# A change to a kernel

A Trainium2 kernel in raw Bass. Each change is traced through the code before it is run; then its result is given, and at the end why.

## The inputs

From the reference program:

~~~python
kernel_name = 'mk_gps_d2_gnn_r16_a771d1'
~~~

The reference program's inputs, by name, type and shape:

~~~text
x: float32 [625, 1024]
src: int32 [20000]
dst: int32 [20000]
edge_type_8: int32 [20000]
L0_gnn_weight: float32 [8, 1024, 1024]
L0_gnn_root: float32 [1024, 1024]
L0_gnn_bias: float32 [1024]
L0_gnn_w_gate: float32 [2048, 1024]
L0_gnn_b_gate: float32 [1024]
L0_mix_Wq: float32 [1024, 1024]
L0_mix_bq: float32 [1024]
L0_mix_Wk: float32 [1024, 1024]
L0_mix_bk: float32 [1024]
L0_mix_Wv: float32 [1024, 1024]
L0_mix_bv: float32 [1024]
L0_mix_Wo: float32 [1024, 1024]
L0_mix_bo: float32 [1024]
L0_ffn_q_nw: float32 [255, 1024]
L0_ffn_q_nb: float32 [255]
L0_ffn_q_w1: float32 [256, 1024, 16]
L0_ffn_q_b1: float32 [256, 16]
L0_ffn_q_w2: float32 [256, 16, 1024]
L0_ffn_q_b2: float32 [256, 1024]
L0_ffn_k_nw: float32 [255, 1024]
L0_ffn_k_nb: float32 [255]
L0_ffn_k_w1: float32 [256, 1024, 16]
L0_ffn_k_b1: float32 [256, 16]
L0_ffn_k_w2: float32 [256, 16, 1024]
L0_ffn_k_b2: float32 [256, 1024]
L0_ffn_v_nw: float32 [255, 1024]
L0_ffn_v_nb: float32 [255]
L0_ffn_v_w1: float32 [256, 1024, 16]
L0_ffn_v_b1: float32 [256, 16]
L0_ffn_v_w2: float32 [256, 16, 1024]
L0_ffn_v_b2: float32 [256, 1024]
L0_ffn_f_nw: float32 [255, 1024]
L0_ffn_f_nb: float32 [255]
L0_ffn_f_w1: float32 [256, 1024, 16]
L0_ffn_f_b1: float32 [256, 16]
L0_ffn_f_w2: float32 [256, 16, 1024]
L0_ffn_f_b2: float32 [256, 1024]
L1_gnn_W: float32 [1024, 1024]
L1_gnn_b: float32 [1024]
L1_mix_Wq: float32 [1024, 1024]
L1_mix_bq: float32 [1024]
L1_mix_Wk: float32 [1024, 1024]
L1_mix_bk: float32 [1024]
L1_mix_Wv: float32 [1024, 1024]
L1_mix_bv: float32 [1024]
L1_mix_Wo: float32 [1024, 1024]
L1_mix_bo: float32 [1024]
L1_ffn_index_b: int32 [128]
L1_ffn_index_t: int32 [128]
L1_ffn_sw1: float32 [512, 1024]
L1_ffn_sb1: float32 [512]
L1_ffn_sw2: float32 [512, 1024]
L1_ffn_sb2: float32 [512]
L1_ffn_sw3: float32 [1024, 512]
L1_ffn_sb3: float32 [1024]
L1_ffn_s_ln_g: float32 [512]
L1_ffn_s_ln_b: float32 [512]
L1_ffn_sg_w: float32 [1, 1024]
L1_ffn_sg_b: float32 [1]
L1_ffn_eg_w: float32 [8, 1024]
L1_ffn_eg_b: float32 [8]
L1_ffn_exp_bias: float32 [8]
L1_ffn_ew1: float32 [8, 512, 1024]
L1_ffn_eb1: float32 [8, 512]
L1_ffn_ew2: float32 [8, 512, 1024]
L1_ffn_eb2: float32 [8, 512]
L1_ffn_ew3: float32 [8, 1024, 512]
L1_ffn_eb3: float32 [8, 1024]
L1_ffn_sel_ln_g: float32 [512]
L1_ffn_sel_ln_b: float32 [512]
~~~

## The kernel

This version passes the check below. Parts that the changes do not touch are left out, as marked.

~~~python
from contextlib import ExitStack
import numpy as np
import concourse.bass as bass
from concourse import mybir
F32 = mybir.dt.float32
BF16 = mybir.dt.bfloat16
F32R = mybir.dt.float32r
I32 = mybir.dt.int32
U32 = mybir.dt.uint32
U16 = mybir.dt.uint16
F16 = mybir.dt.float16
ALU = mybir.AluOpType
# ... lines 13 to 18 left out
NC2 = 2 * HC
D = 1024
P = 128
KC = D // P
# ... lines 23 to 33 left out
STEPS = GROUPS + NT - 1
# ... lines 35 to 38 left out
EXPERTS = 8
HID = 512
HK = HID // P
RING = 8
PAIRS = 4
# ... lines 44 to 93 left out
    at = BESIDE.index((name, m))
# ... lines 95 to 101 left out
AT, SLOT, JOB = {}, [], {}
def _job(name, i, slot):
    AT[name, i] = len(SLOT)
# ... lines 105 to 141 left out
def uses(n, slot):
    return SLOT[:n].count(slot)
STAGES = (["adj", "rank_q", "passed_q", "rank_k", "passed_k", "found_q",
           "rank_v", "passed_v", "found_k", "found_v", "y", "rank_f", "passed_f", "found_f", "x_ffn0",
           "x_mixed1", "gather", "sh", "onehot", "hot"]
          + [f"z{e}" for e in range(EXPERTS)])
def output_job(f, step):
    for part, (first, last) in enumerate(RUNS[f]):
# ... lines 150 to 153 left out
FRONT = ["k0", "v0", "q0", "root"]
FRONT_ORDER = [(_n, _m) for _n in FRONT for _m in range(KC)]
DENSE = ["gcn", "k1", "v1", "q1", "o1", "shared"]
HIGH_ORDER = ([("gcn", 0), ("gcn", 1)] + [b for _m in range(2, KC) for b in (("gcn", _m), ("k1", _m - 2))]
# ... lines 158 to 163 stand in the diff
    def __init__(self, n=0):
        self.n = n
        self.turn = 0
        self.rounds = 0
    def next(self, by=1):
        self.n += by
        return self.now()
    def now(self):
        return self.turn + self.n if not isinstance(self.turn, int) else self.n + self.turn
    def before(self, n):
        had = uses(n, SLOT[n])
        return had if isinstance(self.rounds, int) else self.rounds + had
    def enter(self, i, per):
        self.turn = i * per
        self.rounds = i * (per // PAIRS)
    def leave(self, turns_left, per):
        self.turn = 0
        self.rounds = 0
        self.n += turns_left * per
def gps_kernel(nc, x_tok, xT, wts, tree_w, tree_b2, tree_tab, edges, cols, mix_rows, tree, ident_rows, gate_cols, gate_rows, eb12, eb3,
               sel_rows, idx_rows, idx_cols, out, chunks, n_pieces):
    piece_total = sum(n_pieces.values()) + 4 * 2 * STEPS
    dense_first = n_pieces["first"] + n_pieces["nodes_f"] + 4 * 2 * STEPS
    ctx = ExitStack()
    with ctx:
# ... lines 189 to 192 left out
        def rounded_view(name, of, n, skip=0):
            return nc.alloc_sbuf_tensor_at(name, [P, n], F32R, offset=at_byte[of] + 4 * skip)
        def sem(name):
            return ctx.enter_context(nc.semaphore(name))
# ... lines 197 to 200 left out
        big = sb("big", [P, 7, 5120])
        ring = [sb(f"ring{i}", [P, 1024]) for i in range(RING)]
# ... lines 203 to 261 left out
        def parts_view(name, high, low, past=0):
            return [rounded_view(f"{name}_{n}", "big", KC * NC2 + 2, 5120 * b + skip)[:]
                    for n, b, skip in (("high", high, 0), ("low", low, past))]
        def blocks_of(part):
            return part[:, 0:KC * NC2].rearrange("p (k n) -> p k n", k=KC)
        high_slot = [rounded_view(f"high_{t}", t, 1024)[:] for t in ("tmp_a", "tmp_b")]
        dense_slot = {(b, i): rounded_view(f"dense_{b}_{i}", "big", 1024, 5120 * b + past + 1024 * i)[:]
                      for b, past in ((2, 0), (5, NT * KC)) for i in range(5)}
        front_slot = [rounded_view(f"front_{i}", "big", 1024, 5120 * 4 + at)[:] for i, at in enumerate(
            [6400 + 1024 * i for i in range(6)] + [13280, 1024, 2048])]
        def high_of(name, m):
# ... lines 273 to 279 left out
                return dense_slot[2, 2 + m % 3]
            if name in ("gcn", "root"):
                return high_slot[m % 2]
            if name == "k1":
                return dense_slot[(5, m) if m < 5 else (2, m - 5)]
# ... lines 285 to 290 stand in the diff
        sums_parts = parts_view("sums", 4, 3)
        normed_parts = parts_view("normed", 0, 6, NT * KC)
        heads_parts = parts_view("heads", 3, 4)
        mean_high, mean_low = (blocks_of(m) for m in mean_parts)
        query_parts = parts_view("query", 6, 5)
        key_parts = parts_view("keys", 3, 4)
        value_parts = [rounded_view("values_high", "ring0", NT * D)[0:T, :], rounded_view("values_low", "big", NT * D)[0:T, :]]
        value_high, value_low = (x.rearrange("p (t d) -> p t d", t=NT) for x in value_parts)
        weight_parts = [rounded_view(f"weights_{n}", "big", NT * NC2 + 2, 5120 * b)[0:T, :]
                        for n, b in (("high", 3), ("low", 4))]
        def weights_turned(part):
            return part[:, 0:NT * NC2].rearrange("p (k n) -> p k n", k=NT)
        rel_rows = rounded_view("rel_round", "asum", NT * NC2 + 2)
        rel_round = rel_rows[0:T, :]
        ones_round = rounded_view("ones_round", "big", P, 5120 * 4 + 15200)[:]
        x_low = rounded_view("x_low", "big", 5 * D, 5120 * 3)[0:T, :].rearrange("p (t d) -> p t d", t=NT)
        x_high_rows = rounded_view("x_high", "big", 5 * D, 5120 * 4 + 7832)[:].rearrange("p (t d) -> p t d", t=NT)
# ... lines 308 to 339 left out
        piece_in = [sem(f"piece_in{i}") for i in range(RING)]
        pieces_used = sem("pieces_used")
        product_ready = sem("product_ready")
        psum_free = [sem(f"psum_free{i}") for i in range(PAIRS)]
# ... lines 344 to 407 left out
        front_x_low = sem("front_x_low")
        front_high = sem("front_high")
        front_low = sem("front_low")
        dense_high = sem("dense_high")
# ... lines 412 to 417 stand in the diff
        query_high = sem("query_high")
        values_high = sem("values_high")
        values_low = sem("values_low")
        weights_turned_high = sem("weights_turned_high")
# ... lines 422 to 443 left out
        shared = sb("hid_plan_heads", [P, 1024])
# ... lines 445 to 521 left out
        moe_x = big[:, 3, 3072:4096].rearrange("p (k m) -> p k m", k=KC)
# ... lines 523 to 533 left out
        zT = big[:, 4, 0:512].rearrange("p (k m) -> p k m", k=HK)
# ... lines 535 to 543 left out
        def await_taken(eng, n):
            for s in range(PAIRS):
                if uses(n, s):
                    eng.wait_ge(psum_free[s], uses(n, s))
        def await_one(eng, n):
            eng.wait_ge(psum_free[SLOT[n]], uses(n, SLOT[n]) + 1)
        block = ctx.enter_context(nc.Block())
        @block.sync
        def _(sp):
# ... lines 553 to 558 left out
            def load_piece(src, turn=0):
                at = n[0]
                if at >= RING:
                    sp.wait_ge(pieces_used, turn * RING + (at + 1 - RING))
                sp.dma_start(ring[at % RING][:], src).then_inc(piece_in[at % RING], 16)
# ... lines 564 to 604 left out
            for k in range(KC):
                await_one(sp, JOB["scat"] + k)
# ... lines 607 to 609 left out
        def _(pool):
# ... lines 611 to 635 left out
            for name, m in BESIDE:
                for n in packs_beside(name, m):
                    if n % SHARE == SHARE - 1:
                        continue
                    if n >= 3:
                        pool.wait_ge(product_ready, AT["pack", n - 3] + 1)
# ... lines 642 to 645 left out
                if (name, m) == ("root", ROOTS):
                    pool.wait_ge(xn_rows_spilled, 16)
                    pool.wait_ge(product_ready, AT["o0", KC - 1] + 1)
# ... lines 649 to 666 left out
            for n in range((R + 1) * KC):
                r, m = divmod(n, KC)
                pool.wait_ge(high_ready, n + 1)
                pool.tensor_tensor(low_slot[m], ring[m][:], high_slot[m % 2].bitcast(F32),
                                   ALU.subtract).then_inc(low_ready, 1)
                if r == 0 and m >= 3:
                    t = m - 3
                    pool.wait_ge(product_ready, AT["agg0", KC - 1] + 1)
                    pool.wait_ge(x_high_ready, t + 1)
                    pool.tensor_tensor(x_low[:, t, :], tok(3)[:, t, :], x_high[:, t, :].bitcast(F32),
                                       ALU.subtract).then_inc(x_low_ready, 1)
# ... lines 678 to 696 left out
                if m == KC - 1 and r + 1 < R:
                    pool.wait_ge(heavy_low_ready, r + 1)
                    pool.wait_ge(product_ready, AT[f"agg{r}", KC - 1] + 1)
# ... lines 700 to 706 left out
            def weights_low(name, m):
                pool.wait_ge(dense_high, HIGH_ORDER.index((name, m)) + 1)
                pool.tensor_tensor(low_slot[m], ring[m][:], high_of(name, m).bitcast(F32),
                                   ALU.subtract).then_inc(dense_low, 1)
            def heads_rest(hp):
                pool.wait_ge(heads_high, hp + 1)
                pool.tensor_tensor(blocks_of(heads_parts[1])[:, hp, :], B2[:, hp, :],
                                   blocks_of(heads_parts[0])[:, hp, :].bitcast(F32),
                                   ALU.subtract).then_inc(heads_low, 1)
# ... lines 716 to 721 left out
            def gather_sorted(f, after=None):
                fi = "qkvf".index(f)
                for t in range(NT):
                    if after:
                        await_one(pool, output_job(*after(t)))
# ... lines 727 to 730 left out
            def gather_b2(f, after=None):
                fi = "qkvf".index(f)
                for t in range(NT):
                    if after:
                        await_one(pool, output_job(*after(t)))
# ... lines 736 to 739 left out
            def store_rows(f, after=None):
                for t in range(NT):
                    if after:
                        await_one(pool, output_job(*after(t)))
                    await_one(pool, output_job(f, GROUPS - 1 + t))
# ... lines 745 to 747 left out
            def rows_back_in(f, at, after=None):
                for t in range(NT):
                    if after:
                        await_one(pool, output_job(*after(t)))
# ... lines 752 to 758 left out
            await_one(pool, JOB["ln1_in4"])
# ... lines 760 to 782 left out
            for t in range(NT):
                pool.wait_ge(values_high, t + 1)
                pool.tensor_tensor(value_low[:, t, :], tok(0)[:, t, :], value_high[:, t, :].bitcast(F32),
                                   ALU.subtract).then_inc(values_low, 1)
# ... lines 787 to 790 left out
            await_one(pool, output_job("f", 12))
# ... lines 792 to 804 left out
            for name, m in IN_TURN[KC + AHEAD:2 * KC + AHEAD]:
                weights_low(name, m)
            pool.wait_ge(product_ready, AT["o1", KC - 1] + 1)
            for dst, src in pick_loads:
                pool.dma_start(dst, src).then_inc(picks_in, 16)
# ... lines 810 to 815 stand in the diff
        @block.tensor
        def _(pe):
            job = Count()
            piece = Count()
            held = [0]
            def mm(o, lhsT, rhs, start, stop, inc=None):
                ins = pe.matmul(o, lhsT, rhs, start=start, stop=stop)
                if inc is not None:
                    ins.then_inc(inc, 1)
                elif held[0]:
                    ins.then_inc(pieces_used, held[0])
                    held[0] = 0
                return ins
            def begin(n=None):
                n = job.n if n is None else n
                if uses(n, SLOT[n]):
                    pe.wait_ge(psum_free[SLOT[n]], job.before(n))
                return ps[SLOT[n]]
            def taken_all():
                await_taken(pe, job.n)
            def next_piece():
                n = piece.n
                pe.wait_ge(piece_in[n % RING], piece.turn * (16 // RING) + 16 * (n // RING + 1))
                piece.next()
                return ring[n % RING]
# ... lines 841 to 869 left out
            def split_rows(high, parts, wait, of_input=None, between=()):
                slot = piece.n % RING
                next_piece()
                low = low_slot[slot]
# ... lines 874 to 922 left out
            def dense_tokens(name, layer, bias):
                high, low = normed_parts if layer else mean_parts
                for t in range(NT):
                    acc = begin()
                    for k in range(KC):
# ... lines 928 to 934 left out
                        of = high_of(name, k)
# ... lines 936 to 983 left out
            def norm(name, src, b):
                for t in range(3):
                    rows_of(src, t)
                for t in range(NT):
                    await_one(pe, JOB[f"{name}_in{t}"])
# ... lines 989 to 1007 left out
            def mix(layer):
# ... lines 1009 to 1018 left out
                for m in range(KC + 1):
# ... lines 1020 to 1023 left out
                    if m:
                        hp = m - 1
                        await_one(pe, JOB[f"kv{layer}"] + hp)
                        await_one(pe, JOB[f"q{layer}_{hp}"])
# ... lines 1028 to 1032 left out
                if layer == 0:
                    await_one(pe, JOB[f"apply0_{KC - 1}"])
# ... lines 1035 to 1054 left out
            for r in range(R):
# ... lines 1056 to 1062 left out
                else:
# ... lines 1064 to 1068 left out
                    for m in range(KC):
                        of = slice(P * m, P * (m + 1))
# ... lines 1071 to 1174 left out
            def tree_steps(f, part=0):
# ... lines 1176 to 1187 left out
                def output(parity, behind):
                    n = job.n - behind
                    pe.wait_ge(psum_free[SLOT[n]], job.before(n) + 1)
# ... lines 1191 to 1266 left out
            for t in range(NT):
                await_one(pe, JOB["scores"] + t)
# ... lines 1269 to 1321 left out
            for t in range(NT):
                await_one(pe, JOB[f"ln2_in{t}"])
# ... lines 1324 to 1342 left out
            for m in range(KC):
                dense_rows("gcn", m, sums_parts, None if m else lambda k: await_one(pe, JOB["agg_l1"] + k))
# ... lines 1345 to 1347 left out
            for m in range(KC):
                dense_rows("shared", m, normed_parts)
            taken_all()
            feature_major([(ones[:], sh[:, k, :]) for k in range(HK)])
            pe.wait_ge(operands_ready, stage("gather"))
            acc = begin()
            for k in range(KC):
                for t in range(NT):
                    mm(acc[:, P * k:P * (k + 1)], tok(4)[:, t, P * k:P * (k + 1)], hot_tok[:, t, :],
                       t == 0, t == NT - 1, product_ready if (k, t) == (KC - 1, NT - 1) else None)
            job.next()
            square_sums(sh_sq, HK)
            await_one(pe, JOB["gather"])
            pe.wait_ge(picks_in, 16 * len(pick_loads))
            acc = begin()
            for k in range(KC):
                mm(acc[:, 0:9], moe_x[:, k, :], gate_w[:, k, :], k == 0, k == KC - 1,
                   product_ready if k == KC - 1 else None)
            job.next()
# ... lines 1367 to 1383 stand in the diff
                w = next_piece()
                for a in range(2):
                    feature_major([(w[:, 512 * a + P * k:512 * a + P * (k + 1)], sh[:, k, :])
                                   for k in range(HK)])
                held[0] += 1
            pe.wait_ge(operands_ready, stage("onehot"))
            acc = begin()
            pe.transpose(acc[0:EXPERTS, 0:P], onehot, ident[:]).then_inc(product_ready, 1)
            job.next()
            await_one(pe, JOB["onehotT"])
            pe.wait_ge(rows_in, 16 + 16 * len(moe_loads))
            acc = begin()
            for h in range(2):
                mm(acc[:, 512 * h:512 * h + 512], onehotT, eb3_sb[:, 512 * h:512 * h + 512], True, True,
                   product_ready if h else None)
            job.next()
            def expert_out(e, parity):
                pe.wait_ge(operands_ready, e + stage("z0"))
                acc = begin()
                for k in range(HK):
# ... lines 1404 to 1406 left out
                pe.wait_ge(psum_free[SLOT[job.n]], job.before(job.n) + 1)
# ... lines 1408 to 1424 left out
            for m in range(KC):
                if m == KC // 2:
                    await_one(pe, JOB["exp"] + 4 * EXPERTS - 3)
# ... lines 1428 to 1430 left out
        def _(act):
            told = Count()
            def out_taken(j):
                await_one(act, j)
            def out_ready_at(j):
                act.wait_ge(product_ready, j + 1)
                return ps[SLOT[j]]
            def squares(src, sq, kc):
                for k in range(kc):
                    act.wait_ge(to_scalar, told.next())
# ... lines 1441 to 1459 left out
            def mix_tokens(layer):
# ... lines 1461 to 1470 left out
                for t in range(NT):
# ... lines 1472 to 1476 left out
                    act.activation(v_tok[layer][:, t, :, 0:P], p[0:T, :].rearrange("p (h c) -> p h c", h=KC),
                                   ACT.Copy).then_inc(psum_free[SLOT[j]], 1)
# ... lines 1479 to 1498 left out
            def heads_rounded(hp):
                out_taken(JOB[f"apply1_{hp}"])
                act.activation(blocks_of(heads_parts[0])[:, hp, :], B2[:, hp, :],
                               ACT.Copy).then_inc(heads_high, 1)
            def front_rounded(name, m):
                at = KC * {"k0": 1, "v0": 2, "q0": 3, "root": 4 if m < ROOTS else 5}[name] + m
                act.wait_ge(piece_in[at % RING], 16 * (at // RING + 1))
# ... lines 1506 to 1517 left out
                elif name == "root" and m < ROOTS:
                    act.wait_ge(product_ready, AT["root", m - 3] + 1)
# ... lines 1520 to 1523 left out
                elif name == "root":
                    act.wait_ge(product_ready, AT["root", m - 2] + 1)
                act.activation(high_of(name, m), ring[m][:], ACT.Copy).then_inc(front_high, 1)
            def weights_rounded(name, m):
                at = dense_first + KC * DENSE.index(name) + m
                act.wait_ge(piece_in[at % RING], 16 * (at // RING + 1))
                if name == "gcn" and m >= 2:
                    act.wait_ge(product_ready, AT["gcn", m - 2] + 1)
                if (name, m) == ("k1", 0):
                    act.wait_ge(bias_ready, 2)
                if (name, m) in IN_TURN:
                    i = IN_TURN.index((name, m))
                    before = IN_TURN[i - AHEAD] if i >= AHEAD else ("v1", NT - 1)
                    act.wait_ge(product_ready, (AT[f"q1_{before[1]}", 0] if before[0] == "q1" else AT[before]) + 1)
                act.activation(high_of(name, m), ring[m][:], ACT.Copy).then_inc(dense_high, 1)
            def take_packs(name, m):
                for n in packs_beside(name, m):
# ... lines 1541 to 1544 left out
                    act.activation(halves(pack_out[n % 2]), halves(p[0:T + 1, :])[:, :, 0:HC],
                                   ACT.Copy).then_inc(psum_free[SLOT[j]], 1)
# ... lines 1547 to 1569 left out
            def root_of_var(t):
                act.wait_ge(to_scalar, told.next())
                act.activation(ln_scale[t], ln_scale[t], ACT.Sqrt).then_inc(from_scalar, 1)
            def scale_rows(name, t, b):
                act.wait_ge(to_scalar, told.next())
# ... lines 1575 to 1581 left out
            def take_turned(j, dst, t):
                p = out_ready_at(j)
                act.activation(dst[:, :, T * t:T * (t + 1)].rearrange("p (h k) n -> p h k n", h=2),
                               halves(p[:])[:, :, 0:4 * T].rearrange("p h (k n) -> p h k n", k=4),
                               ACT.Copy).then_inc(psum_free[SLOT[j]], 1)
            def turned(x, t):
                return x[:, :, T * t:T * (t + 1)].rearrange("p (h k) n -> p h k n", h=2)
            def round_turned(j, t):
                p = out_ready_at(j)
                act.activation(turned(blocks_of(normed_parts[0]), t),
                               halves(p[:])[:, :, 0:4 * T].rearrange("p h (k n) -> p h k n", k=4),
                               ACT.Copy).then_inc(turned_high, 1)
# ... lines 1594 to 1627 left out
            def take_block(name, m, dst, bias):
                j = AT[name, m]
                act.activation(halves(dst[:, m, :]), halves(out_ready_at(j)[:])[:, :, 0:HC], ACT.Identity,
                               bias=col[:, COLS[bias] + m:COLS[bias] + m + 1]).then_inc(psum_free[SLOT[j]], 1)
            await_taken(act, JOB["ln0_back4"] + 1)
            act.dma_start(xn_dram, XN).then_inc(xn_spilled, 16)
            for k in range(KC):
                act.activation(mean_high[:, k, :], XN[:, k, :], ACT.Copy).then_inc(front_x_high, 1)
# ... lines 1636 to 1651 left out
            def store_mixed(m):
                await_one(act, AT["o0", m])
# ... lines 1654 to 1666 left out
            def weights_high(r, m):
                act.wait_ge(piece_in[m], 16 * ((6 * KC + KC * r) // RING + 1))
# ... lines 1669 to 1673 left out
                act.activation(high_slot[m % 2], ring[m][:], ACT.Copy).then_inc(high_ready, 1)
            def relation_counts(r):
# ... lines 1676 to 1678 left out
                act.activation(rel_round[:, 0:NT * NC2], counts[:, at:at + NT * NC2],
                               ACT.Copy).then_inc(rel_ready, 1)
            def heavy_rounded(r):
                act.wait_ge(heavy_raw_in, 16 * r)
                act.activation(heavy_high, heavy_raw.bitcast(U16), ACT.Copy).then_inc(heavy_high_ready, 1)
            def gate_input(k):
                act.wait_ge(to_scalar, told.next())
                act.activation(B3[:, k, :], B2[:, k, :], ACT.Tanh)
                act.activation(blocks_of(u_parts[0])[:, k, :], B2[:, k, :], ACT.Copy).then_inc(from_scalar, 1)
            act.wait_ge(pack_added, packs)
            for t in range(NT):
                act.activation(rel[:, t, :], counts[:, NC2 * t:NC2 * (t + 1)], ACT.Copy).then_inc(first_ready, 1)
                if t == 0:
                    act.dma_start(degree_int, counts_wide[T:T + 1, :]).then_inc(degrees_in, 16)
            for r in range(R):
                for m in range(2):
                    weights_high(r, m)
                for m in range(KC):
                    p = out_ready_at(AT[f"agg{r}", m])
                    act.activation(halves(mean_high[:, m, :]), halves(p[:])[:, :, 0:HC],
                                   ACT.Copy).then_inc(sums_high, 1)
# ... lines 1700 to 1702 left out
                    if m == (DEGREES + 3 if r == 0 else 2):
                        if r == 0:
                            act.wait_ge(inverse_stored, 16)
                        else:
                            await_one(act, AT[f"rel{r - 1}", KC - 1])
                        act.dma_start(mu[:], inv_dram[r:r + 1, :].broadcast_to([P, NC2])).then_inc(inverse_in, 16)
                if r == 0:
                    act.wait_ge(counts_stored, 16)
                    act.wait_ge(counts_added, 1)
                    for t in range(NT):
                        act.activation(x_high[:, t, :], tok(3)[:, t, :], ACT.Copy).then_inc(x_high_ready, 1)
# ... lines 1714 to 1727 left out
                if r == 0:
                    act.wait_ge(heavy_x_in, 16)
                    act.activation(x_heavy_round, x_heavy, ACT.Copy).then_inc(heavy_x_ready, 1)
# ... lines 1731 to 1741 left out
            act.wait_ge(to_scalar, told.next())
            act.activation(dis, dis, ACT.Sqrt).then_inc(from_scalar, 1)
            for t in range(NT):
# ... lines 1745 to 1747 left out
                act.activation(adj_tmp[:, t, 4 * T:N], p[0:T, 512:512 + T], ACT.Identity,
                               scale=dis[:, t:t + 1]).then_inc(psum_free[SLOT[j]], 1)
            act.drain()
            act.activation(adjT[:, :, 0:N], adj_tmp[:, :, 0:N], ACT.Copy).then_inc(adj_stored, 1)
# ... lines 1752 to 1757 left out
            def round_sorted(j, part, t, done):
                p = out_ready_at(j)
                act.activation(turned(blocks_of(part), t),
                               halves(p[:])[:, :, 0:4 * T].rearrange("p h (k n) -> p h k n", k=4),
                               ACT.Copy).then_inc(done, 1)
            def values_rounded(t):
                act.wait_ge(rows_back["v"], 16 * NT)
                act.activation(value_high[:, t, :], tok(0)[:, t, :], ACT.Copy).then_inc(values_high, 1)
# ... lines 1766 to 1769 left out
            for t in range(NT):
                act.wait_ge(to_scalar, told.next())
# ... lines 1772 to 1776 left out
            high = weights_turned(weight_parts[0])
            for t in range(NT):
                p = out_ready_at(JOB["probsT"] + t)[0:T, :]
                act.activation(high[:, 0:4, T * t:T * (t + 1)], p[:, 0:4 * T].rearrange("p (k c) -> p k c", k=4), ACT.Copy)
                act.activation(high[:, 4, T * t:T * (t + 1)], p[:, 512:512 + T], ACT.Copy).then_inc(weights_turned_high, 1)
            for t in range(NT):
                act.activation(y_high[:, t, :], out_ready_at(JOB["tokB"] + t)[0:T, :],
                               ACT.Copy).then_inc(y_high_ready, 1)
            for m in range(KC):
                j = AT["sort_f", m]
                act.activation(halves(B4[:, m, :]), halves(out_ready_at(j)[:])[:, :, 0:HC],
                               ACT.Copy).then_inc(psum_free[SLOT[j]], 1)
# ... lines 1789 to 1792 left out
            for m in range(KC):
                p = out_ready_at(JOB["agg_l1"] + m)
                act.activation(halves(blocks_of(sums_parts[0])[:, m, :]), halves(p[:])[:, :, 0:HC],
                               ACT.Copy).then_inc(l1_sums_high, 1)
# ... lines 1797 to 1806 left out
            for c in range(HK):
                j = JOB["shared"] + 2 * c
                if 2 * c + AHEAD < KC:
                    weights_rounded("shared", 2 * c + AHEAD)
                act.wait_ge(product_ready, j + 1)
                if c >= 2:
                    out_taken(j - 3)
                act.activation(halves((tmp_a, tmp_b)[c % 2][:, 0:NC2]), pair(j), ACT.Silu,
# ... lines 1815 to 1841 stand in the diff
            heard = Count()
            def product(rows=P):
                v.wait_ge(product_ready, job.now() + 1)
                p = pair(job.n, rows)
                job.next()
                return p
            def wide(rows=P):
                v.wait_ge(product_ready, job.now() + 1)
                p = ps[SLOT[job.n]][0:rows, :]
                job.next()
                return p
            def freed():
                return psum_free[SLOT[job.n - 1]]
# ... lines 1855 to 1858 left out
            def norm_mixed(dst):
                v.memset(dst[:, :, N:NC2], 0.0)
                def half(t, h):
# ... lines 1862 to 1934 left out
            def norm_rows(b):
                v.wait_ge(out_stored["f"], 16 * NT)
                pad_parts(normed_parts)
                def add_rows(t):
# ... lines 1939 to 1941 left out
                    v.tensor_tensor(tok(3)[:, t, :], ps[SLOT[j]][0:T, :], tok(b)[:, t, :],
                                    ALU.add).then_inc(psum_free[SLOT[j]], 1)
# ... lines 1944 to 1969 left out
            def turned_rest(j, t, had):
                v.wait_ge(turned_high, had + t + 1)
                high, low = (blocks_of(x)[:, :, T * t:T * (t + 1)].rearrange("p (h k) n -> p h k n", h=2)
                             for x in normed_parts)
                v.tensor_tensor(low, halves(ps[SLOT[j]][:])[:, :, 0:4 * T].rearrange("p h (k n) -> p h k n", k=4),
                                high.bitcast(F32), ALU.subtract).then_inc(psum_free[SLOT[j]], 1)
            def part_bias(layer):
                v.wait_ge(rows_in if layer else front_rows_in, 16)
                v.tensor_copy(bias_high[layer], bias_raw[layer])
                v.tensor_tensor(bias_signs[layer], ident[:, 1:2].broadcast_to([P, P]),
                                ident[:, 0:1].broadcast_to([P, P]), ALU.subtract)
                v.tensor_copy(bias_rows[layer], iota_n[:, 0:1].broadcast_to([P, 2 * D]))
                v.drain()
                v.scalar_tensor_tensor(bias_rows[layer][0:2, :], bias_raw[layer], ident[0:2, 1:2],
                                       bias_high[layer].bitcast(F32), ALU.mult, ALU.subtract
                                       ).then_inc(bias_ready, 1)
            def weights_low(name, m):
                v.wait_ge(dense_high, HIGH_ORDER.index((name, m)) + 1)
                v.tensor_tensor(low_slot[m], ring[m][:], high_of(name, m).bitcast(F32),
                                ALU.subtract).then_inc(dense_low_v, 1)
            def front_rest(name, m):
                v.wait_ge(front_high, FRONT_ORDER.index((name, m)) + 1)
                v.tensor_tensor(low_slot[m], ring[m][:], high_of(name, m).bitcast(F32),
                                ALU.subtract).then_inc(front_low, 1)
            def xn_rest(k):
# ... lines 1995 to 2000 stand in the diff
                                ALU.mult).then_inc(freed(), 1)
# ... lines 2002 to 2007 stand in the diff
                    v.tensor_scalar(halves(rstd[:]), product(), 1.0 / (kc * P - 1), None,
                                    ALU.mult).then_inc(freed(), 1)
                    scalar_done()
                    v.tensor_scalar(rstd[:], rstd[:], eps, None, ALU.add).then_inc(to_scalar, 1)
# ... lines 2012 to 2030 left out
            def take_token_major(b):
                for t in range(NT):
                    v.tensor_copy(tok(b)[:, t, 0:D], wide(T)).then_inc(freed(), 1)
# ... lines 2034 to 2079 left out
            def mix_norm(layer, hp):
                of = head_norm[hp % 2]
# ... lines 2082 to 2114 left out
            def route_keys(f):
# ... lines 2116 to 2121 left out
                v.tensor_copy(leaf_c, wide(T)[:, 0:NT]).then_inc(freed(), 1)
# ... lines 2123 to 2175 left out
            def route_order(f):
                fi = "qkvf".index(f)
                assert job.n == JOB[f"order_{f}"]
                if f == "f":
                    v.tensor_copy(leaf_i[0:T, fi, :], wide(T)[:, 0:NT]).then_inc(freed(), 1)
# ... lines 2181 to 2194 left out
                v.tensor_tensor(plan[:, fi, 1, :], iota_n[0:1, 0:STEPS], groups, ALU.subtract).then_inc(freed(), 1)
                v.drain()
                v.engine_nop().then_inc(plan_ready, 1)
            def tree_steps(f, part=0):
# ... lines 2199 to 2205 left out
                def hidden(g, tile, parity):
                    v.drain()
                    scalar_done()
                    v.scalar_tensor_tensor(hid[:, 2 + parity, :], leaf_sorted[f][:, bass.ds(tile * T, T)],
                                           col[:, bass.ds(g + COLS["row_leaf"], 1)], hid[:, parity, :],
                                           ALU.is_equal, ALU.mult).then_inc(psum_free[SLOT[job.n]], 1)
                    job.next()
                def output(tile):
                    acc = out_rows[:, bass.ds(tile * D, D)]
                    v.tensor_tensor(acc, wide(T), acc, ALU.add).then_inc(freed(), 1)
# ... lines 2216 to 2338 left out
            half = packs // 2
# ... lines 2340 to 2474 left out
            def u_rest(k):
                scalar_done()
                high, low = (blocks_of(x)[:, k, :] for x in u_parts)
                v.tensor_tensor(low, B2[:, k, :], high.bitcast(F32), ALU.subtract).then_inc(u_low_ready, 1)
            for r in range(R):
                for m in range(KC):
                    p = product()
                    v.wait_ge(sums_high, r * KC + m + 1)
                    v.tensor_tensor(halves(mean_low[:, m, :]), p, halves(mean_high[:, m, :].bitcast(F32)),
                                    ALU.subtract).then_inc(freed(), 1)
# ... lines 2485 to 2585 left out
            def sorted_rest(parts, t, done):
                p = wide()
                v.wait_ge(done, t + 1)
                high, low = (blocks_of(x)[:, :, T * t:T * (t + 1)].rearrange("p (h k) n -> p h k n", h=2) for x in parts)
                v.tensor_tensor(low, halves(p)[:, :, 0:4 * T].rearrange("p h (k n) -> p h k n", k=4),
                                high.bitcast(F32), ALU.subtract).then_inc(freed(), 1)
# ... lines 2592 to 2614 left out
            high, low = (weights_turned(part) for part in weight_parts)
            for t in range(NT):
# ... lines 2617 to 2621 left out
                v.tensor_tensor(low[:, 4, at], p[:, 512:512 + T], high[:, 4, at].bitcast(F32),
                                ALU.subtract).then_inc(freed(), 1)
# ... lines 2624 to 2627 left out
            for t in range(NT):
                p = wide(T)
                v.wait_ge(y_high_ready, t + 1)
                v.tensor_tensor(y_low[:, t, :], p, y_high[:, t, :].bitcast(F32), ALU.subtract
                                ).then_inc(psum_free[SLOT[JOB["tokB"] + t]], 1)
# ... lines 2633 to 2650 left out
            for m in range(KC):
# ... lines 2652 to 2654 left out
                high, low = (blocks_of(x)[:, m, :] for x in sums_parts)
                v.wait_ge(l1_sums_high, m + 1)
                v.tensor_tensor(halves(low), p, halves(high.bitcast(F32)), ALU.subtract).then_inc(freed(), 1)
# ... lines 2658 to 2690 left out
            by_expert = ident[:, 0:2 * EXPERTS].rearrange("p (e c) -> p e c", c=2)
            own_rows = eb_rows[0:2 * EXPERTS, :]
            v.tensor_reduce(second_row, by_expert[0:2 * EXPERTS, :, 1], AX_X, ALU.add)
            v.tensor_copy(eb_rows, iota_n[:, 0:1].broadcast_to([P, 2 * HID]))
            v.tensor_tensor(eb_signs.rearrange("p (e m) -> p e m", e=EXPERTS),
                            by_expert[:, :, 1:2].broadcast_to([P, EXPERTS, P]),
                            by_expert[:, :, 0:1].broadcast_to([P, EXPERTS, P]), ALU.subtract)
# ... lines 2698 to 2701 left out
            v.scalar_tensor_tensor(own_rows, eb_raw, second_row, own_rows.bitcast(F32), ALU.mult, ALU.subtract
                                   ).then_inc(eb_ready, 1)
            for c in range(HK):
                await_one(v, job.n)
                job.next()
                p = product()
# ... lines 2708 to 2713 stand in the diff
            v.tensor_tensor(score, wide()[:, 0:9], gate_b[:, 0:9], ALU.add).then_inc(freed(), 1)
            v.drain()
            v.engine_nop().then_inc(to_scalar, 1)
            scalar_done()
# ... lines 2718 to 2738 left out
            v.tensor_scalar(pair_s, pair_s, c3, None, ALU.subtract).then_inc(to_scalar, 1)
# ... lines 2740 to 2753 left out
            def expert_hidden(u):
                v.wait_ge(psum_free[SLOT[job.n]], job.before(job.n) + 1)
# ... lines 2756 to 2759 left out
            def expert_norm(e, u):
# ... lines 2761 to 2770 left out
                v.tensor_scalar(z, z, aggr[:, 0:1], c1, ALU.subtract, ALU.mult)
# ... lines 2772 to 2774 left out
                v.tensor_tensor(z, z, sel_gb[:, 0:HID], ALU.mult)
                v.drain()
                v.tensor_tensor(z, z, sel_gb[:, HID:2 * HID], ALU.add)
                v.drain()
                v.tensor_scalar(z, z, onehot[:, e:e + 1], None, ALU.mult).then_inc(operands_ready, 1)
            expert_hidden(0)
            expert_norm(0, 0)
# ... lines 2782 to 2787 stand in the diff
            v.drain()
            v.reciprocal(mu[:], mu[:])
            v.drain()
            v.tensor_tensor(halves(rstd[:]), product(), halves(mu[:]), ALU.mult).then_inc(freed(), 1)
            v.scalar_tensor_tensor(hot_share, hot_m, mix_w[:, 1:2], mu[:], ALU.mult, ALU.mult)
            def add_shared(k):
# ... lines 2794 to 2817 stand in the diff
            v.drain()
            last = wide()
            v.tensor_tensor(e_acc[:, 0:D // 2], last[:, 0:D // 2], e_acc[:, 0:D // 2], ALU.add).then_inc(half_added, 1)
            v.tensor_tensor(e_acc[:, D // 2:], last[:, D // 2:], e_acc[:, D // 2:], ALU.add).then_inc(freed(), 1)
            v.drain()
# ... lines 2823 to 2838 left out
def tree_tables():
# ... lines 2840 to 2842 left out
    wide = out[:, P:2 * P].copy().view(np.uint16)
# ... lines 2844 to 2939 left out
~~~

## The check

Each version is built for the chip and then run in the instruction-level simulator with its race detector on. The run must end, and the outputs must be finite and agree with the reference within bounds. A version can fail by a data race, a semaphore race, a deadlock, NaN or inf, wrong values, a read of memory that it has not written, or a refusal by the build. The simulator fills memory that was never written with NaN and refuses most reads of bytes that still belong to an earlier tile. The race detector takes semaphore waits and drains, with what follows from them, as order. Queue order serves between TensorE's matmuls and transposes, except in the row-tile case below; on another engine it does not order a compute instruction's write after an earlier compute instruction's read, whatever the distance. It also counts as data races, when nothing orders them, two engines on one PSUM bank and 32-partition quadrant, reads included; two matmuls from different row tiles of one tiling mode into one bank and quadrant; and two Pool instructions in which different Q7 cores both read or both write the same 16 partitions, the cores being counted from each operand's start partition. A wait on an engine's compute instruction covers its earlier compute instructions. Most reads of SBUF or PSUM bytes last written under another tensor's name are refused, padding included.

## Change 1, to the kernel above

~~~diff
--- before.py
+++ after.py
@@ -158,6 +158,10 @@
               + [("k1", 6), ("k1", 7)] + [(_n, _m) for _n in DENSE[2:] for _m in range(KC)])
 LOW_BY_VECTOR = [("v1", _m) for _m in range(1, KC, 2)]
 LOW_BY_POOL = [b for b in HIGH_ORDER if b not in LOW_BY_VECTOR]
+def expert_piece(e, i):
+    return KC * len(DENSE) + 12 * e + i
+def expert_job(e, a):
+    return JOB["exp"] + 4 * (e - 1) + a if e else JOB["hid0"] + a
 AHEAD = 4
 IN_TURN = [(_n, _m) for _n in DENSE[3:] for _m in range(KC)]
 class Count:
@@ -285,6 +289,10 @@
             if name == "v1":
                 return dense_slot[(2, 3 + m) if m < 2 else (5, m - 2) if m < 7 else (2, 0)]
             return dense_slot[5, IN_TURN.index((name, m)) % AHEAD]
+        expert_slot = [rounded_view(f"expert_{i}", "big", 1024, at)[:] for i, at in enumerate(
+            [1024 * i for i in range(5)] + [5120 * 6 + 1024 * i for i in range(3)])]
+        moe_high, moe_low = (rounded_view(f"moe_{n}", "big", 1024, 5120 * 5 + HK * NC2 + 1024 * i)[:]
+                             for i, n in enumerate(("high", "low")))
         low_slot = [rounded_view(f"low_{i}", f"ring{i}", 1024)[:] for i in range(RING)]
         mean_parts = parts_view("mean", 0, 1)
         u_parts = parts_view("u", 6, 2)
@@ -412,6 +420,9 @@
         dense_low = sem("dense_low")
         dense_low_v = sem("dense_low_v")
         bias_ready = sem("bias_ready")
+        experts_high = sem("experts_high")
+        experts_low = sem("experts_low")
+        moe_low_ready = sem("moe_low_ready")
         l1_sums_high = sem("l1_sums_high")
         turned_high = sem("turned_high")
         keys_high = sem("keys_high")
@@ -810,6 +821,9 @@
             pool.dma_start(eb_raw, eb12).then_inc(eb_in, 16)
             for name, m in IN_TURN[2 * KC + AHEAD:]:
                 weights_low(name, m)
+            await_one(pool, JOB["gather"])
+            pool.tensor_tensor(moe_low, moe_x.rearrange("p k m -> p (k m)"), moe_high.bitcast(F32),
+                               ALU.subtract).then_inc(moe_low_ready, 1)
             pool.wait_ge(rows_free, 1)
             for dst, src in moe_loads:
                 pool.dma_start(dst, src).then_inc(rows_in, 16)
@@ -1367,17 +1381,22 @@
             def expert_hidden(e):
                 for a in range(2):
                     acc = begin()
-                    for k in range(KC):
-                        if k % 2 == 0:
-                            w = next_piece()
-                        mm(acc[:, 0:512], moe_x[:, k, :], w[:, 512 * (k % 2):512 * (k % 2) + 512],
-                           k == 0, False)
-                        if k % 2:
-                            held[0] += 1
+                    for i in range(HK * a, HK * (a + 1)):
+                        low = low_slot[piece.n % RING]
+                        next_piece()
+                        pe.wait_ge(experts_low, KC * e + i + 1)
+                        for half in range(2):
+                            k = 2 * (i - HK * a) + half
+                            of, at = slice(P * k, P * (k + 1)), slice(512 * half, 512 * half + 512)
+                            for n, (part, w) in enumerate(((moe_high, expert_slot[i]), (moe_low, expert_slot[i]),
+                                                           (moe_high, low))):
+                                mm(acc[:, 0:512], part[:, of], w[:, at], (k, n) == (0, 0), False)
+                        held[0] += 1
                     mm(acc[:, 0:512], eb_signs[:, e * P:(e + 1) * P], eb_rows[:, HID * a:HID * (a + 1)],
                        False, True, product_ready)
                     job.next()
             pe.wait_ge(eb_ready, 1)
+            pe.wait_ge(moe_low_ready, 1)
             expert_hidden(0)
             pe.wait_ge(operands_ready, stage("sh"))
             for m in range(0, KC, 2):
@@ -1815,27 +1834,45 @@
                                bias=col[:, COLS["sb1"] + c:COLS["sb1"] + c + 1]).then_inc(psum_free[SLOT[j]], 1)
                 if 2 * c + AHEAD < KC:
                     weights_rounded("shared", 2 * c + AHEAD + 1)
+            def expert_rounded(e, i):
+                at = dense_first + expert_piece(e, i)
+                act.wait_ge(piece_in[at % RING], 16 * (at // RING + 1))
+                if e:
+                    act.wait_ge(product_ready, expert_job(e - 1, i // HK) + 1)
+                else:
+                    act.wait_ge(product_ready, AT["shared", KC - 1] + 1)
+                act.activation(expert_slot[i], ring[at % RING][:], ACT.Copy).then_inc(experts_high, 1)
+            for i in range(5):
+                expert_rounded(0, i)
             squares(sh, sh_sq, HK)
             j = JOB["gather"]
-            act.activation(moe_x.rearrange("p k m -> p (k m)"), out_ready_at(j)[:],
-                           ACT.Copy).then_inc(psum_free[SLOT[j]], 1)
+            act.activation(moe_x.rearrange("p k m -> p (k m)"), out_ready_at(j)[:], ACT.Copy)
+            act.activation(moe_high, out_ready_at(j)[:], ACT.Copy).then_inc(psum_free[SLOT[j]], 1)
+            for i in range(5, KC):
+                expert_rounded(0, i)
             sqrt_rstd(JOB["sh_squares"])
             act.wait_ge(to_scalar, told.next())
             act.activation(score, score, ACT.Sigmoid).then_inc(from_scalar, 1)
             act.wait_ge(to_scalar, told.next())
             act.activation(mix_w, pair_s, ACT.Exp).then_inc(from_scalar, 1)
-            def expert(j, turn=0):
-                act.wait_ge(product_ready, turn + (j + 1))
+            def turned_taken(e):
+                j = JOB["exp"] + (4 * e + 2 if e + 1 < EXPERTS else 4 * e)
+                act.activation(zT.rearrange("p k m -> p (k m)"), out_ready_at(j)[:, 0:HID],
+                               ACT.Copy).then_inc(psum_free[SLOT[j]], 1)
+            def expert(e):
+                j = expert_job(e, 0)
+                act.wait_ge(product_ready, j + 1)
                 act.activation(tmp_a[:, 0:HID], ps[SLOT[j]][:, 0:HID], ACT.Silu).then_inc(psum_free[SLOT[j]], 1)
+                if e:
+                    turned_taken(e - 1)
                 act.wait_ge(to_scalar, told.next())
                 act.activation(c0, c0, ACT.Sqrt).then_inc(from_scalar, 1)
-            expert(JOB["hid0"])
-            with act.Fori(0, EXPERTS // 2 - 1) as i:
-                told.enter(i, 2)
-                for u in range(2):
-                    expert(JOB["exp"] + 4 * u, i * 8)
-            told.leave(EXPERTS // 2 - 2, 2)
-            expert(JOB["exp"] + 4 * EXPERTS - 8)
+            expert(0)
+            for e in range(1, EXPERTS):
+                for i in range(KC):
+                    expert_rounded(e, i)
+                expert(e)
+            turned_taken(EXPERTS - 1)
         @block.vector
         def _(v):
             job = Count()
@@ -1995,6 +2032,11 @@
                 v.wait_ge(front_x_high, k + 1)
                 v.tensor_tensor(mean_low[:, k, :], XN[:, k, :], mean_high[:, k, :].bitcast(F32),
                                 ALU.subtract).then_inc(front_x_low, 1)
+            def expert_low(e, i):
+                v.wait_ge(experts_high, KC * e + i + 1)
+                low = low_slot[expert_piece(e, i) % RING]
+                v.tensor_tensor(low, ring[expert_piece(e, i) % RING][:], expert_slot[i].bitcast(F32),
+                                ALU.subtract).then_inc(experts_low, 1)
             def layernorm(src, dst, kc, eps, ready, unbiased=False, affine=False):
                 v.drain()
                 v.tensor_scalar(halves(mu[:]), product(), 1.0 / (kc * P), None,
@@ -2002,6 +2044,8 @@
                 v.drain()
                 for k in range(kc):
                     v.tensor_tensor(dst[:, k, :], src[:, k, :], mu[:], ALU.subtract).then_inc(to_scalar, 1)
+                for i in range(4, KC):
+                    expert_low(0, i)
                 assert job.n == JOB["gather"]
                 job.next()
                 if unbiased:
@@ -2708,6 +2752,8 @@
                 v.scalar_tensor_tensor(halves(sh[:, c, :]), p, bias("sb2", c),
                                        halves((tmp_a, tmp_b)[c % 2][:, 0:NC2]), ALU.add,
                                        ALU.mult).then_inc(freed(), 1)
+            for i in range(4):
+                expert_low(0, i)
             v.drain()
             layernorm(sh, sh, HK, EPS, "sh", affine=True)
             v.memset(c3, 0.0).then_inc(rows_free, 1)
@@ -2782,6 +2828,9 @@
             for m in range(KC):
                 v.tensor_scalar(halves(B2[:, m, :]), product(), bias("sb3", m), None,
                                 ALU.add).then_inc(freed(), 1)
+                if m:
+                    expert_low(1, m - 1)
+            expert_low(1, KC - 1)
             v.tensor_copy(onehotT, wide(EXPERTS)[:, 0:P]).then_inc(freed(), 1)
             v.tensor_copy(e_acc, wide()).then_inc(freed(), 1)
             v.tensor_scalar(halves(mu[:]), product(), 1.0, None, ALU.max).then_inc(freed(), 1)
@@ -2794,24 +2843,26 @@
                 v.scalar_tensor_tensor(B2[:, k, :], rstd[:], 1.0, B2[:, k, :], ALU.add, ALU.mult)
                 v.drain()
                 v.tensor_tensor(RES[1][:, k, :], RES[1][:, k, :], B2[:, k, :], ALU.add)
-            def take_turned_hidden():
-                v.tensor_copy(zT.rearrange("p k m -> p (k m)"), wide()[:, 0:HID]).then_inc(freed(), 1)
             def take_expert():
                 v.tensor_tensor(e_acc, wide(), e_acc, ALU.add).then_inc(freed(), 1)
             v.drain()
             for e in range(1, EXPERTS - 1):
                 expert_hidden(e % 2)
-                take_turned_hidden()
+                job.next()
                 expert_norm(e, e % 2)
+                for i in range(2):
+                    expert_low(e + 1, i)
                 take_expert()
+                for i in range(2, KC):
+                    expert_low(e + 1, i)
                 add_shared(e - 1)
             expert_hidden((EXPERTS - 1) % 2)
-            take_turned_hidden()
+            job.next()
             expert_norm(EXPERTS - 1, (EXPERTS - 1) % 2)
             for k in range(EXPERTS - 2, KC):
                 add_shared(k)
             job.next()
-            take_turned_hidden()
+            job.next()
             job.next(-2)
             take_expert()
             job.next()
~~~

### Trace

1. The diff, hunk by hunk.
 - `expert_piece(e, i)` = 48 + 12e + i. `expert_job(e, a)` names the hidden products.
 - `expert_slot`: five F32R views of 1024 words in block 0 of `big`, three in block 6. `moe_high` and `moe_low` sit in block 5 from `HK * NC2`.
 - Three semaphores: `experts_high`, `experts_low`, `moe_low_ready`.
 - Pool: `moe_low` after `JOB["gather"]`.
 - PE: `expert_hidden` takes three products per half piece and waits on `experts_low`; a new wait on `moe_low_ready`.
 - ACT: `expert_rounded`, a second copy into `moe_high`, `turned_taken` (zT moves here from Vector), and the `Fori` unrolled.
 - Vector: `expert_low`, called before and inside `layernorm`, in the `sb3` loop and in the expert loop; `take_turned_hidden` becomes `job.next()`.

2. Piece numbering. PE takes eight pieces in `expert_hidden(0)`, then `for m in range(0, KC, 2)` takes four. Relative to `dense_first`: `expert_hidden(0)` has 48..55, the shared output 56..59, expert 1's hidden 60..67. The formula gives 60 for (1, 0) and 67 for (1, 7). `weights_rounded` pairs `at % RING` with `ring[m]`, so `dense_first` is a multiple of 8 and `expert_piece % RING` is the right slot.

3. Are the new views free when first written? `normed_parts` occupy block 0 and block 6 from `NT * KC`, and the "shared" products read them. `expert_rounded(0, i)` waits for `AT["shared", KC - 1] + 1`. PE matmuls complete in program order by the Trainium skill's TensorE page, so those reads are over. The shared weights' slots in block 5 are idle by the gather product, which precedes `moe_high`. Some other tenants of these blocks are in lines left out.

4. Does `moe_low` read settled data? ACT writes `moe_x`, then `moe_high`, and only the second increments `psum_free`. Pool waits with `await_one(pool, JOB["gather"])`, and a wait covers ACT's earlier copy. PE waits on `moe_low_ready`. All operands are SBUF, legal for Pool. Closed.

5. Reuse of `expert_slot[i]`: `expert_rounded(e, i)` waits on `expert_job(e - 1, i // HK) + 1`. PE reads slots 0..3 for a = 0 and 4..7 for a = 1, and had waited on `experts_low`, so Vector's reads are covered too. The write of `low_slot` over `ring` follows `experts_high`, hence the DMA and ACT's read. Closed.

6. zT on ACT: turned job of e is `exp + 4e + 2`, of the last `exp + 28`, matching `4 * EXPERTS - 3` = 29 for the last output. `turned_taken(e)` waits for a transpose issued after the previous expert's output matmuls, so the overwrite is ordered. One increment per job remains, since Vector now only calls `job.next()`.

7. Expert 0's ring. Pieces 48..55 need `pieces_used` (relative) of 41..48. The last shared-weight piece, 47, is held until the next `mm` without an increment. After `taken_all()` that is the first matmul of `feature_major([(ones[:], sh...` for the sums. ACT rounds pieces 5..7 after the gather copies, and Vector asks for them after its subtractions, which release `squares`. PE reaches gather without Vector's `expert_low(0, 4..7)`. No cycle here.

8. Expert 1's ring. Vector runs, for m = 0..7, `product()` of `sb3` and, from m = 1, `expert_low(1, m - 1)`; then `expert_low(1, KC - 1)`; only then `v.tensor_copy(onehotT, wide(EXPERTS)[:, 0:P])`. What does each call need? `load_piece` waits for `at + 1 - RING`.
 - (1, 0): piece 60 needs count 53, piece 52 used. Released inside `expert_hidden(0)`.
 - (1, 3): piece 63 needs 56, piece 55 used. Released by the first shared-output matmul.
 - (1, 6): piece 66 needs 59, piece 58 used. Released by the first matmul on piece 59, before the product m = 6.
 - (1, 7): piece 67 needs 60, piece 59 used.

9. When is piece 59 released? After its two `feature_major` calls comes `held[0] += 1`. A held count leaves only through `mm`, at `elif held[0]: ins.then_inc(pieces_used, held[0])`, on a call with no `inc`. Next on PE is `pe.transpose(acc[0:EXPERTS, 0:P], onehot, ident[:]).then_inc(product_ready, 1)`, which bypasses `mm`. Then `await_one(pe, JOB["onehotT"])`. The first eligible call is h = 0 of the `eb3_sb` matmuls, where `product_ready if h else None` gives None; it stands after that wait.

10. Does the wait on `onehotT` depend on Vector? Its `psum_free` increment is the `tensor_copy(onehotT, ...)` with `freed()`. That stands behind `expert_low(1, 7)`, which does `v.wait_ge(experts_high, 16)`. The sixteenth increment is ACT's `expert_rounded(1, 7)`, which waits on `piece_in` for piece 67. SP waits on `pieces_used` for piece 59. PE holds that increment behind the `onehotT` wait. The cycle closes: Vector, ACT, SP, PE, Vector.

11. Could anything break the cycle? The loop over m, the transpose and the `eb3` block are all printed, with no other `mm` between them. Piece 67 shares slot 3 with piece 59, so it cannot load early. In the old order Vector copied `onehotT` straight after the eighth `sb3` product, needing no later piece.

12. The later experts. `expert_low(e + 1, 0..1)` before `take_expert` needs only hidden pieces 4 and 5 of expert e, already released. `expert_low(e + 1, 7)` needs the last output piece, released at the latest by the first matmul of `expert_hidden(e + 1)`, which needs only `expert_low(e + 1, 0)`. On the printed lines these trips would run; the prologue is the exception.

13. Weighing: the remaining doubts on space tenants rest on unseen lines. The cycle of steps 8 to 10 does not depend on timing and is met in the handover from expert 0 to expert 1. The forecast is a hang, with Vector on `experts_high`, ACT on `piece_in`, SP on `pieces_used` and PE on `psum_free` of `onehotT`.

Verdict before the run: it deadlocks (chance of passing: 4 in 100).

### Result

The version deadlocked.

~~~text
DeadlockException: Deadlock detected!
simulate(): machine quiescent with 9 timeline(s) still parked — deadlock:
  Core 0: ACT waits for SP, SP waits for PE, PE waits for ACT.
  The program has branches, so an instruction said to be still to come may never run.
  Core 0: ACT is stuck at I-21696 (EventSemaphore, just before kernel.py:1844): piece_in3 (Sem103) is 960 and must be >= 976. SP I-1926 (DMACopy, kernel.py:574) adds 16 on each pass of its loop, and SP is stuck in that loop at I-29555; 1 more instruction would add to it.
  Core 0: SP is stuck at I-29555 (FusedRegOps, just before kernel.py:574): pieces_used (Sem108) is 475 and must be >= 476. PE I-18601 (Matmult, kernel.py:836) would add 1, but comes 1 instruction after I-18600, where PE is stuck; 88 more instructions would add to it.
  Core 0: PE is stuck at I-18600 (EventSemaphore, just before kernel.py:836): psum_free1 (Sem111) is 184 and must be >= 185. ACT I-21699 (Activation, kernel.py:1865) would add 1, but comes 3 instructions after I-21696, where ACT is stuck; 10 more instructions would add to it.
  Core 0: PL is stuck at I-29366 (EventSemaphore, just after kernel.py:829): barrier_Pool_Activation_PE_DVE_SP_gather (Sem96) is 0 and must be >= 4. ACT I-29357 (Drain, just after kernel.py:1860) would add 1, but comes 135 ins
~~~

## Trying a fix

Steps 8 to 10 found it: `piece_in3` at 976 is piece 67, `pieces_used` at 476 piece 59's release, `psum_free1` at 185 likely Vector's `onehotT` copy; the named Silu needs later PE work. That copy must precede `expert_low(1, KC - 1)`, the only call needing piece 67.

~~~diff
--- before.py
+++ after.py
@@ -2831,6 +2831,6 @@
                 if m:
                     expert_low(1, m - 1)
+            v.tensor_copy(onehotT, wide(EXPERTS)[:, 0:P]).then_inc(freed(), 1)
             expert_low(1, KC - 1)
-            v.tensor_copy(onehotT, wide(EXPERTS)[:, 0:P]).then_inc(freed(), 1)
             v.tensor_copy(e_acc, wide()).then_inc(freed(), 1)
             v.tensor_scalar(halves(mu[:]), product(), 1.0, None, ALU.max).then_inc(freed(), 1)
~~~

With the copy first, PE can pass `onehotT`, and the `h = 0` matmul releases piece 59; SP loads piece 67, ACT rounds it and Vector continues. The job order and all counts stay the same. The later trips need only pieces whose release does not wait for the call in question. The risk is a second fault that the hang hid: unseen tenants of the new `big` views, or `zT` now written by ACT. Chance of passing: 77 in 100.

The patched version passed the check.

The run confirms that the new order ends the hang; the patched version was not run on a chip. The patch cures the fault and keeps every part of the change; `expert_low(1, KC - 1)` merely starts after the copy. The cause's "the only call needing piece 67" holds for Vector alone: ACT's `expert_rounded(1, 7)` and PE's `expert_hidden(1)` need it too. Placing the call after the `e_acc` copy is another possible mend.

## Why change 1 failed

The rule comes from the code: a held release must not sit behind a wait that needs the later piece whose load it lets in. Before the change, the `onehotT` copy needed no later piece, so it could not hold PE back from the matmul that carries the release. A chip would hang too (not run): the Trainium skill's page on debugging hangs lists unsatisfiable semaphore waits as a cause.

The trace in hindsight. The forecast was right, and by the real cause. Steps 8 to 10 decided it, and they hold. The message's 976 and 476 both lead to absolute piece 483, which is relative piece 67 if `dense_first` is 416, a multiple of 8 as step 2 inferred. Its visible PE edge names ACT where steps 10 and 13 have Vector, and the printed part of the message has no line for Vector. The patch moves nothing but Vector's copy ahead of `expert_low(1, KC - 1)`, and its pass bears out Vector's part. Step 3 on other tenants and step 12 on later experts leaned on left-out lines, as did step 6 on zT; the patched version's pass clears these for the simulator only.

To carry over. When a consumer of streamed pieces is inserted before a PSUM copy, find the exact instruction that releases the ring slot it needs; a deferred release such as `held` may sit behind the very copy that now waits.
